# A change to a kernel

A Trainium2 kernel in raw Bass. Each change is traced through the code before it is run; then its result is given, and at the end why.

## The inputs

The reference program's inputs, by name, type and shape:

~~~text
L0_attn_x: float32 [2, 1024, 128]
L0_attn_w_qkv: float32 [128, 384]
L0_attn_w_out: float32 [128, 128]
L0_attn_head_scales: float32 [8]
L0_ffn_norm1_w: float32 [128]
L0_ffn_norm2_w: float32 [128]
L0_ffn_Wq: float32 [128, 128]
L0_ffn_Wdkv: float32 [64, 128]
L0_ffn_Wuk: float32 [128, 64]
L0_ffn_Wuv: float32 [128, 64]
L0_ffn_Wo: float32 [128, 128]
L0_ffn_ln_g: float32 [64]
L0_ffn_ln_b: float32 [64]
L0_ffn_gate_w: float32 [4, 128]
L0_ffn_gate_b: float32 [4]
L0_ffn_W1: float32 [4, 512, 128]
L0_ffn_b1: float32 [4, 512]
L0_ffn_W2: float32 [4, 128, 512]
L0_ffn_b2: float32 [4, 128]
~~~

## The kernel

This version passes the check below. Parts that the changes do not touch are left out, as marked.

~~~python
import struct
from contextlib import ExitStack
import numpy as np
import concourse.bass as bass
from concourse.bass import IndirectOffsetOnAxis
from concourse import mybir
F32 = mybir.dt.float32
BF16 = mybir.dt.bfloat16
I32 = mybir.dt.int32
ALU = mybir.AluOpType
ACT = mybir.ActivationFunctionType
AX_X = mybir.AxisListType.X
P = 128
B, T, C = 2, 1024, 128
NT = B * T // P
TB = T // P
NB = B * T // 512
HG = 4
VW = 32
E, HID = 4, 512
HC = HID // P
LAT = 64
SLOTS = 3
# ... lines 24 to 34 left out
        self.groups = B * self.gb
        self.gw = HG * hd
        self.kprod = len(products) * hd
PRODUCTS = [(0, 0), (0, 1), (1, 0), (1, 1), (0, 2), (2, 0)]
ATT = [Attention(0, 16, PRODUCTS, 16 ** -0.5), Attention(1, 8, PRODUCTS, 8 ** -0.5)]
HALF = P // 2
MAXIMA = 3
# ... lines 42 to 44 left out
HALVED = range(ATT[0].groups + 1)
SORTED = [(0, (0, 1))]
DENSE = [(b, i) for b in range(B) for i in range(2) if not any(b == sb and i in si for sb, si in SORTED)]
def tokens_of(s):
    b, blocks = SORTED[s]
    return [TB * b + 4 * i + t for i in blocks for t in range(4)]
# ... lines 51 to 64 left out
END = [max(s for s in range(NS) if STEPS[s][0] == qb) for qb in range(T // 512)]
# ... lines 66 to 71 left out
UNITS = exp_units()
NU = len(UNITS)
LAST_UNIT = [max(v for v in range(NU) if UNITS[v][0] == s) for s in range(NS)]
# ... lines 75 to 91 left out
MOST = {"scores": 2, "row maxima": 2, "turns": 2, "side": 3}
# ... lines 93 to 97 left out
def attention():
    out = []
    total = HG * sum(st[3] for st in STEPS)
    for F in range(NF):
        passed, done = 0, {}
        for v, (st, _, nh) in enumerate(UNITS):
            out.append((F + passed / total, ("scores", F, v)))
            passed += 2 * nh * STEPS[st][3]
            done[st] = F + passed / total
        for st in range(NS):
            if STEPS[st][4]:
                out.append((done[st], ("mask", F, st)))
            out.append((done[st], ("pv", F, st)))
            if st in END:
                q = END.index(st)
                out += [(done[st], ("evac", F, q)), (done[st], ("turn", F, q))]
    return out
MAX_AHEAD, MAX_LENGTH = 1.2, 0.9
def maxima_steps():
    out = []
    for F in range(NF):
        first = F - (MAX_AHEAD if F else 1.0)
        for u in range(NX):
            out.append((first + MAX_LENGTH * u / NX, ("max", F, u)))
        for q in ((0, 1) if F == 0 else (2,)):
            pos = first + MAX_LENGTH * (NX0 / NX if (F, q) == (0, 0) else 1)
            out += [(pos, (kind, F, q)) for kind in ("combine", "turnmax", "rows")]
# ... lines 125 to 157 left out
def by_rows(s):
    n, J = len(tokens_of(s)), rows_of_tiles(s)
    out = [("rank", s), ("places", s)] + [("scatter", s, t) for t in range(n)]
# ... lines 161 to 164 left out
    out += [("collect", s, t) for t in range(n)]
    return out + [("collected", SORTED[s][0], i) for i in SORTED[s][1]]
READER = {"rank": "places", "row_turn": "row_feat", "tile_hidden": "tile_relu", "tile_out": "tile_sum", "feed": "feat", "y": "residual", "latent": "lat_copy", "lat_turn": "lat_feat", "v_proj": "v_out",
          "gate": "pick", "hidden": "relu", "expert": "pick_up"}
def spread(steps, first, last):
# ... lines 170 to 175 stand in the diff
        out.extend((pos, stream, s) for pos, s in steps)
    for b in range(B):
        for i in range(2):
            add(("first", b, i), spread(before_first(b, i), *FIRST[b][i]))
            add(("before", b, i), spread(between(b, i), *BETWEEN[b][i]))
            add(("after", b, i), spread(ready(b, i), *READY[b][i]))
            if (b, i) in DENSE:
                add("result", spread(experts(b, i), *EXPERTS[b][i]))
            add("result", spread(results(b, i), *RESULTS[b][i]))
    for s in range(len(SORTED)):
# ... lines 186 to 192 stand in the diff
    add("once", [(F - 2, ("ones", F)) for F in range(ATT[0].groups, ATT[0].groups + SLOTS)])
    return out
FIRST = [[(-2.0, -1.5), (-1.6, -1.1)], [(-0.5, 0.0), (-0.1, 0.4)]]
BETWEEN = [[(1.2, 1.21), (2.0, 2.01)], [(3.4, 4.9), (4.1, 5.6)]]
READY = [[(7.4, 7.9), (8.1, 8.4)], [(11.4, 11.6), (12.1, 12.2)]]
# ... lines 198 to 200 left out
OWN_LANE = {"evac": "out of banks", "turn": "out of banks", "combine": "row maxima", "turnmax": "row maxima",
            "rows": "row maxima", "proj": "projections", "rotate": "projections", "rotated": "projections",
            "v_proj": "values", "v_out": "values"}
OWN_LANE |= {kind: kind for kind in (
    "scatter", "sorted", "row_turn", "row_feat", "bring", "tile_hidden", "tile_relu", "tile_out", "tile_sum", "tile_store",
    "collect", "rank_made", "hidden", "relu", "expert", "pick_up", "x1", "x12", "scores", "pv", "mask", "copy_v", "quiet",
                                     "pads", "ones", "halves", "weights", "moe_weights", "b2_parts", "partners")}
def lane(stream, step):
    kind = step[0]
    if kind in ("max", "load"):
        return step[:4] if kind == "load" else step[:2]
# ... lines 212 to 216 left out
PE, DVE, ACTE, POOL, SP = "pe", "dve", "act", "pool", "sp"
HOP = 0.07
AFTER_ISSUE = {PE: 0.17, DVE: 0.0, ACTE: 0.0, POOL: 0.0, SP: 2.2}
URGENT = 0.6
FEED, BACKLOG = 0.2, 2.0
SP_IDLE = 5.0
COSTS = {"rank": (PE, 0.7), "places": (DVE, 2.8), "scatter": (POOL, 1.27), "sorted": (SP, 0.4),
         "bring": (POOL, 1.1), "row_turn": (PE, 0.2), "row_feat": (ACTE, 0.3), "tile_hidden": (PE, 1.3), "tile_relu": (ACTE, 1.2), "tile_out": (PE, 1.4),
# ... lines 225 to 231 stand in the diff
         "hat": (POOL, 1.3), "x12": (POOL, 1.3), "gate": (PE, 0.95), "pick": (DVE, 2.1), "hidden": (PE, 1.0),
         "relu": (ACTE, 0.6), "expert": (PE, 1.15), "pick_up": (DVE, 1.4), "layer_norm": (DVE, 1.4), "out": (SP, 0.5),
         "copy_v": (POOL, 0.66), "pads": (POOL, 3.6), "ones": (POOL, 4.0), "halves": (POOL, 1.7), "weights": (SP, 5.2), "moe_weights": (SP, 1.1),
         "partners": (POOL, 2.4), "quiet": (PE, 0.0)}
def costs(step):
    kind = step[0]
    if kind == "scores":
# ... lines 239 to 241 left out
        return [(PE, rounds * (cols / 2400 + 0.03)), (ACTE, 0.17 + 2 * cols / 1180)]
    if kind == "max":
# ... lines 244 to 246 left out
        return [(PE, rounds * ((masked + nh * w) / 2400 + 0.03)), (DVE, 0.15 + 2 * nh * w / 960)]
    if kind == "pv":
        return [(PE, 0.16 + 0.00165 * STEPS[step[2]][3])]
    if kind == "turn":
        return [(PE, 0.6), (DVE, 0.65)]
    if kind == "turnmax":
        return [(PE, 0.12), (DVE, 1.25)]
    if kind == "load":
        queue = POOL if step[1:3] == (0, 1) else SP
        return [(queue, 0.55 * len(PRODUCTS) if queue == POOL else 0.34 * len(PRODUCTS) * (1 + GROUPS[step[1]][0].n))]
    if kind == "b2_parts":
        return [(DVE, 3.0), (SP, 1.2)]
    if kind == "r1":
        return [(DVE, 0.7) if step[1] < 8 else (POOL, 1.17)]
    if kind == "lo":
        return [(DVE, 0.7) if step[1] < 4 else (POOL, 1.17)]
    if kind == "root" and step[4] == 0:
        return [(DVE, 0.4 if step[1] == "x1" else 0.2)]
    if kind == "root" and step[1] in ("x1", "latent"):
        return [(DVE, 0.95)]
    if kind == "expert" and step[4] == 0:
        return [(PE, 1.45)]
    return [COSTS[kind]]
START = {PE: 5.0, DVE: 6.5, ACTE: 1.0, POOL: 6.4, SP: 4.5}
# ... lines 271 to 274 left out
def needs(step):
    kind, *a = step
    last_group = lambda n, b: ATT[0].groups * n + ATT[n].gb * (b + 1) - 1
# ... lines 278 to 307 left out
        return [("v_proj", *a)] + [("copy_v", last_group(0, a[1]))] * a[0]
    if kind == "copy_v":
        at, g = GROUPS[a[0]]
        return [("v_out", at.n, g // at.gb, i) for i in range(2)] + [("pv", a[0] - VSLOTS, NS - 1)] * (a[0] >= VSLOTS)
    if kind == "load":
        F, k, half = a
# ... lines 314 to 320 stand in the diff
    if kind == "max":
        F, u = a
        half = (u >= NX0) if F in HALVED else 2
        out = [("load", F, k, h) for k in range(2) for h in ((0, 1) if half is True else (int(half),))]
        return out + [("pads", F)] * (F < SLOTS) + [("halves",)] * (F == ATT[0].groups)
    if kind == "combine":
        return []
    if kind == "turnmax":
        return [("combine", *a)]
    if kind == "rows":
        return [("turnmax", *a)]
    if kind == "scores":
        F, v = a
        if F == 0:
            return [("rows", 0, int(UNITS[v][0] > END[0]))]
        return [("rows", F, 2)]
    if kind == "mask":
        return [("scores", a[0], LAST_UNIT[a[1]])]
    if kind == "pv":
        F, st = a
        out = [("mask", F, st) if STEPS[st][4] else ("scores", F, LAST_UNIT[st]), ("copy_v", F)]
        if st in [min(s for s in range(NS) if STEPS[s][0] == q) for q in range(2)]:
            before = (F, 0) if st > END[0] else (F - 1, 1)
            out += [("evac", *before)] * (before[0] >= 0)
        return out
    if kind == "evac":
        return [("pv", a[0], END[a[1]])]
    if kind == "turn":
        return [("evac", *a)]
# ... lines 350 to 405 left out
    if kind == "b2_parts":
        return [("weights",), ("store", 5), ("rows", 1, 2)]
    if kind == "partners":
        return [("weights",)]
    if kind == "weights":
        return [("rows", 0, 1)]
    if kind == "moe_weights":
        return [("rows", 2, 2)]
    if kind == "quiet":
        return [("turn", NF - 1, 1)]
    if kind == "rank_made":
        return [("rows", 1, 2)]
    if kind == "collected":
        return [("collect", sorted_set(*a), t) for t in range(len(tokens_of(sorted_set(*a))))] + [("x12", *a)]
# ... lines 420 to 424 left out
SORTED_KINDS = {"places", "scatter", "sorted", "row_turn", "row_feat", "bring", "tile_hidden", "tile_relu", "tile_out",
# ... lines 426 to 429 left out
    before = lambda what, k: [(what, s, j - k)] * (j >= k)
# ... lines 431 to 435 left out
        return [("places", s), ("lo", 15), ("moe_weights",)] + before("tile_hidden", 2)
# ... lines 437 to 468 left out
def order(wanted):
# ... lines 470 to 532 left out
    while any(lanes.values()):
        best = []
        for name, waiting in lanes.items():
# ... lines 536 to 538 left out
            if at is not None:
                best.append((at[0], waiting[0][0], name, 0, at[1]))
# ... lines 541 to 589 left out
def plan():
    nth, turn_of, seen = {}, {}, {}
    for s in SCHEDULE:
# ... lines 593 to 595 left out
        nth[s] = seen[kind]
        if kind == "feed" and s[1][:3] == "att":
            assert ("turn", ATT[0].groups * int(s[1][3]) + ATT[int(s[1][3])].gb * (s[2] + 1) - 1, s[3]) in nth, s
# ... lines 599 to 603 left out
def nth(*step):
    return NTH[step]
def build(nc, a, out):
    ctx = ExitStack()
    with ctx:
        def sb(name, shape, dt=F32):
            return ctx.enter_context(nc.sbuf_tensor(name, shape, dt))
        def sem(name):
            return ctx.enter_context(nc.semaphore(name))
# ... lines 613 to 635 left out
        cos = sb("cos", [P, T])
        sin = sb("sin", [P, T])
# ... lines 638 to 644 left out
        xn = sb("xn", [P, NT, C])
        feat = sb("feat", [P, B * T])
# ... lines 647 to 653 left out
        vall = sb("vall", [P, B * T])
# ... lines 655 to 666 left out
        qs = sb("qs", [P, SLOTS, HG * T], BF16)
        ks = sb("ks", [P, SLOTS, HG, T], BF16)
# ... lines 669 to 672 left out
        mparts = sb("mparts", [P, SLOTS, HG, TB, 2])
        nmax = sb("nmax", [P, SLOTS + 1, HG * TB])
        nrow = sb("nrow", [HG * TB, 2, P])
        nparts = sb("nparts", [HG * TB, SLOTS + 1, 3, P], BF16)
# ... lines 677 to 688 left out
        place = sb("place", [P, TB, E])
# ... lines 690 to 692 left out
        expert_of = sb("expert_of", [P, TB + E - 1], I32)
        scr = [[nc.dram_tensor(f"scr{n}{k}", [3, B, C, T], BF16, kind="Internal").ap() for k in "qk"]
# ... lines 695 to 697 left out
        done = {k: sem("done_" + k) for k in STEP_KINDS if k not in (
            "scores", "max", "store", "load", "rows", "out", "quiet", "weights", "moe_weights", "scatter", "sorted", "tile_store", "collect", "turn", "turnmax",
            "b2_parts", "combine")}
        x_in = [sem(f"x_in{n}") for n in range(NB)]
        wqkv_in, geo_in, w_in, cs_in, moe_in, b2_in = (
# ... lines 703 to 709 stand in the diff
        wk_made, b2_split, b2_moved = sem("wk_made"), sem("b2_split"), sem("b2_moved")
        scored, exped = sem("scored"), sem("exped")
        given, taken = sem("given"), sem("taken")
        combined = sem("combined")
        ns_hi, ns_mid, np_ready = sem("ns_hi"), sem("ns_mid"), sem("np_ready")
        rc_done = sem("rc_done")
        stored = [sem(f"stored{i}") for i in range(PARTS)]
        qk_in = [[sem(f"qk_in{i}{j}") for j in range(2)] for i in range(SLOTS)]
        k_first = [sem(f"k_first{j}") for j in range(2)]
        rows_first, rows_in, out_done = sem("rows_first"), sem("rows_in"), sem("out_done")
        block = ctx.enter_context(nc.Block())
        def queries(F, more, h, lo, n):
            at = GROUPS[F][0]
            if at.n == 0:
                first = HG * 512 * (lo // 512) + h * 512 + lo % 512
                return qs[0:P - MAXIMA + more, F % SLOTS, first:first + n]
            base, first = HALF * (h // 2), h % 2 * T + lo
            return qs[base:base + HALF - MAXIMA + more, F % SLOTS, first:first + n]
        def keys(F, more, h, lo, n):
            at = GROUPS[F][0]
            if at.n == 0:
                return ks[0:P - MAXIMA + more, F % SLOTS, h, lo:lo + n]
            base = HALF * (h // 2)
            return ks[base:base + HALF - MAXIMA + more, F % SLOTS, h % 2, lo:lo + n]
        def loaded(F, i):
# ... lines 735 to 741 stand in the diff
        def stored_value(M):
            return 16 * (M // PARTS + 1)
        def scores_at(F, v):
            s, _, nh = UNITS[v]
            first = BANK_OF["scores", F, v]
# ... lines 747 to 753 left out
        def by_group(at, b):
            return vall[:, b * T:(b + 1) * T].rearrange("p (g i w) -> p g i w", g=at.gb, i=TB)
        def root_rows(of, t):
            rows = {"x1": slice(0, 2), "result": slice(0, 1), "latent": slice(1, 2), "rms1": slice(1, 2)}[of]
            return (rstd[:, rows.start + k:rows.stop + k, t] for k in (0, 2, 4))
# ... lines 759 to 764 left out
        def columns(b, i):
            return slice(b * T + i * 512, b * T + i * 512 + 512)
        def load(queue, F, k, half):
            at, g = GROUPS[F]
            for i in ((half,), (half,), (0, 1))[half]:
                M = block_of(at.n, g // at.gb, k, i)
# ... lines 771 to 773 left out
            elif F >= SLOTS:
                queue.wait_ge(scored, (F - SLOTS + 1) * NU)
            cols = (slice(0, T // 2), slice(T // 2, T), slice(0, T))[half]
            for j, pair in enumerate(at.products):
                src = scr[at.n][k][pair[k]].rearrange("b c t -> (b c) t")[g * at.gw:(g + 1) * at.gw, cols]
                if at.n == 1:
                    for pair_of in range(2):
                        first = HALF * pair_of + j * at.hd
                        to = (qs, ks)[k][first:first + at.hd, F % SLOTS]
                        to = (to[:, 0:2 * T].rearrange("p (h t) -> p h t", h=2) if k == 0 else to[:, 0:2, :])[:, :, cols]
                        heads = src[pair_of * at.gw // 2:(pair_of + 1) * at.gw // 2, :]
                        queue.dma_start(to, heads.rearrange("(h d) t -> d h t", d=at.hd)).then_inc(qk_in[F % SLOTS][half % 2], 16)
                    continue
                part = slice(j * at.hd, (j + 1) * at.hd)
                if k == 1:
                    to = ks[part, F % SLOTS, :, cols]
                else:
                    to = qs[part, F % SLOTS, (slice(0, HG * 512), slice(HG * 512, HG * T), slice(0, HG * T))[half]]
                    to = to.rearrange("p (h t) -> p h t", h=HG)
                queue.dma_start(to, src.rearrange("(h d) t -> d h t", d=at.hd)).then_inc(
                    k_first[half] if (F, k) == (0, 1) else qk_in[F % SLOTS][half % 2], 16)
        @block.sync
        def _(sp):
            x_view = a["x"].rearrange("b (t p) c -> p (b t) c", p=P)
            for n in range(NB):
                sp.dma_start(x0[:, 4 * n:4 * n + 4, :], x_view[:, 4 * n:4 * n + 4, :]).then_inc(x_in[n], 16)
                if n == 0:
                    sp.dma_start(w_qkv[:, :], a["w_qkv"]).then_inc(wqkv_in, 16)
                    sp.dma_start(hs[:, :], a["hs"]).then_inc(geo_in, 16)
                    sp.dma_start(sign[:, :, :], a["sign"].rearrange("p (h j) -> p h j", j=3)).then_inc(geo_in, 16)
            def weights():
                for dst, src in [(w_out[:, :], "w_out"), (wq2[:, 0, :], "WqT"), (wdkv[:, :], "WdkvT"),
# ... lines 806 to 809 left out
                    sp.dma_start(dst, a[src]).then_inc(w_in, 16)
                sp.dma_start(b2, a["b2"]).then_inc(b2_in, 16)
                sp.dma_start(cos[:, :], a["cos"]).then_inc(cs_in, 16)
                sp.dma_start(sin[:, :], a["sin"]).then_inc(cs_in, 16)
            def moe_weights():
                for dst, src in [(w1[:, :], "W1T"), (w2[:, :, :], "W2T"), (b1[:, :], "b1T")]:
                    sp.dma_start(dst, a[src]).then_inc(moe_in, 16)
                sp.dma_start(numbers[:, :], a["numbers"]).then_inc(rows_set, 16)
                any_rows = a["x"].rearrange("b t c -> (b t) c")[0:P * (TB + E - 1), :]
# ... lines 819 to 825 stand in the diff
            def tile_store(s, j):
                sp.wait_ge(done["tile_sum"], nth("tile_sum", s, j))
                sp.dma_start(rows_out[j * P:(j + 1) * P, :], tile_y[:, j % 2, :]).then_inc(y_stored[j % 2], 16)
            def move_b2():
                sp.wait_ge(b2_split, 3)
                for p in range(3):
                    sp.dma_start(b2p[p:p + 1, :], b2s[:, p, :]).then_inc(b2_moved, 16)
            def store(M):
                n, b, k, i = split_block(M)
                sp.wait_ge(done["lo"], nth("lo", M))
                dst = scr[n][k][:, b, :, i * 512:(i + 1) * 512]
                sp.dma_start(dst.rearrange("a c t -> c a t"), parts[:, M % PARTS, :, :]).then_inc(stored[M % PARTS], 16)
            def rows(F, q):
                n, place, nth_split = maxima_of(F, q)
                sp.wait_ge(np_ready, nth_split)
                cols = (slice(0, HG * 512), slice(HG * 512, HG * T), slice(0, HG * T))[q]
# ... lines 842 to 851 stand in the diff
                        to = to.rearrange("a (c x) -> a c x", c=2)
                    sp.dma_start(to, src).then_inc(rows_in if q else rows_first, 16)
            o_view = out.rearrange("b (t p) c -> p (b t) c", p=P)
            for kind, *args in SCHEDULE:
                if kind == "store":
                    store(*args)
                elif kind == "load" and args[:2] != [0, 1]:
                    load(sp, *args)
                elif kind == "rows":
                    rows(*args)
# ... lines 862 to 871 left out
                elif kind == "out":
                    b, i = args
                    sp.wait_ge(done["layer_norm"], nth("layer_norm", 2, b, i))
                    sp.dma_start(tiles(o_view, b, i), tiles(xn, b, i)).then_inc(out_done, 16)
            sp.wait_ge(out_done, 16 * NB)
        @block.gpsimd
        def _(pool):
# ... lines 879 to 899 left out
            def halves_of(slot, part, n):
                return (ks[part, slot, :, :].rearrange("p h t -> p (h t)")[:, 0:n].bitcast(F32),
                        qs[part, slot, 0:n].bitcast(F32))
            def pads(slot):
                pool.wait_ge(*before)
                keys32, queries32 = halves_of(slot, slice(96, P), HG * T)
# ... lines 906 to 908 left out
            def halves():
# ... lines 910 to 913 left out
                for first, base in ((0, HALF), (HALF, 0)):
                    part = slice(first, first + HALF)
# ... lines 916 to 920 left out
            def partners():
                pool.wait_ge(w_in, 16 * 12)
                half = ATT[1].hd // 2
                for w in (wq2, wuk):
                    own = w[:, 0, :].rearrange("p (h d) -> p h d", d=2 * half)
                    pair = w[:, 1, :].rearrange("p (h d) -> p h d", d=2 * half)
                    pool.tensor_scalar(pair[:, :, 0:half], own[:, :, half:2 * half], -1.0, None, ALU.mult).then_inc(done["partners"], 1)
                    pool.tensor_copy(pair[:, :, half:2 * half], own[:, :, 0:half]).then_inc(done["partners"], 1)
            def ones(F):
                pool.wait_ge(scored, (F - SLOTS + 1) * NU)
                pool.wait_ge(*before)
                for first in (32, HALF + 32):
                    keys32, queries32 = halves_of(F % SLOTS, slice(first, first + 32), 2 * T)
# ... lines 934 to 945 left out
            def mask(F, s):
                p = pr[:, s % PSLOTS, :, 0:P]
                pool.wait_ge(exped, nth("scores", F, LAST_UNIT[s]))
                pool.affine_select(out=p, in_=p, compare_op=ALU.is_ge, fill=0.0, base=0,
                                   pattern=[[0, HG], [1, P]], channel_multiplier=-1).then_inc(done["mask"], 1)
# ... lines 951 to 955 left out
                pool.memset(first_tile[:, :], 0.0).then_inc(order_made, 1)
                pool.wait_ge(order_made, 4)
                pool.affine_select(out=below[:, :], in_=below[:, :], compare_op=ALU.is_ge, fill=0.0,
                                   base=-1, pattern=[[1, P]], channel_multiplier=-1).then_inc(done["rank_made"], 1)
            def scatter(s, t):
# ... lines 961 to 970 stand in the diff
                if j >= 2:
                    pool.wait_ge(done["tile_hidden"], nth("tile_hidden", s, j - 2))
                e = pool.value_load(expert_of[0:1, j:j + 1], min_val=0, max_val=E - 1)
                pool.tensor_copy(cos[:, j % 2 * HID:(j % 2 + 1) * HID], w1[:, bass.ds(e * HID, HID)]).then_inc(done["bring"], 1)
            def collect(s, t):
# ... lines 976 to 979 left out
                pool.indirect_dma_start(xn[:, tokens_of(s)[t], :], None, rows_out[:, :],
                                        IndirectOffsetOnAxis(ap=place_of[:, t:t + 1], axis=0)).then_inc(collected_in[t // 4], 16)
            for step in SCHEDULE:
                kind, *args = step
                if kind == "load" and args[:2] == [0, 1]:
                    load(pool, *args)
# ... lines 986 to 1008 left out
                elif kind == "mask":
                    mask(*args)
                elif kind == "rotated":
                    M, = args
# ... lines 1013 to 1015 left out
                    pool.tensor_tensor(rope[:, 2, :], rope[:, 0, :], rope[:, 1, :], ALU.add).then_inc(done["rotated"], 1)
                elif kind == "r1" and args[0] >= 8:
                    M, = args
# ... lines 1019 to 1022 left out
                elif kind == "lo" and args[0] >= 4:
                    M, = args
# ... lines 1025 to 1029 left out
                elif kind == "x1":
                    b, i = args
                    pool.wait_ge(done["root"], nth("root", "x1", b, (i,), 1))
                    for t in range(TB * b + 4 * i, TB * b + 4 * i + 4):
                        last = pool.tensor_scalar(x1[:, t, :], xn[:, t, :], mv[:, t, 0:1], rstd[:, 2, t:t + 1],
                                                  ALU.subtract, ALU.mult)
                    last.then_inc(done["x1"], 1)
                elif kind == "hat":
# ... lines 1038 to 1041 left out
                    pool.tensor_tensor(tiles(xn, b, i), tiles(x0, b, i),
                                       rstd[:, 3, t0:t0 + 4].unsqueeze(2).broadcast_to([P, 4, C]),
                                       ALU.mult).then_inc(done["hat"], 1)
                elif kind == "x12":
                    b, i = args
                    pool.wait_ge(done["hat"], nth("hat", b, i))
                    pool.tensor_tensor(tiles(x0, b, i), tiles(x0, b, i), tiles(x1, b, i), ALU.add).then_inc(done["x12"], 1)
# ... lines 1049 to 1052 left out
        def _(pe):
            def wait_bank(*step):
                for reader in FREED_BY.get(step, ()):
                    if reader[0] == "scores":
# ... lines 1057 to 1061 left out
            def maxima(F, u):
# ... lines 1063 to 1066 left out
                if u == MAX_ORDER[F][NX0] and F in HALVED:
                    pe.wait_ge(qk_in[F % SLOTS][1], loaded(F, 1))
                    if F == 0:
                        pe.wait_ge(k_first[1], 16 * len(ATT[0].products))
                if u == MAX_ORDER[F][0]:
                    if ("pads", F) in NTH:
                        pe.wait_ge(done["pads"], 2 * nth("pads", F))
                    pe.wait_ge(qk_in[F % SLOTS][0], loaded(F, 0))
                    if F == 0:
                        pe.wait_ge(k_first[0], 16 * len(ATT[0].products))
                    if F == ATT[0].groups:
# ... lines 1078 to 1099 left out
            def scores(F, v):
                st, h0, nh = UNITS[v]
                qb, j, lo, n, _ = STEPS[st]
                wait_bank("scores", F, v)
                if F == 0 and UNITS[v] == (END[0] + 1, 0, 1):
                    pe.wait_ge(rows_in, 48)
                if v == 0:
                    if F:
                        pe.wait_ge(rows_in, rows_value(F))
# ... lines 1109 to 1117 left out
            def weigh(F, st):
# ... lines 1119 to 1122 left out
                if j == 4 * qb and (F or qb):
                    pe.wait_ge(done["evac"], nth("evac", F, qb) - 1)
                pe.wait_ge(exped, nth("scores", F, LAST_UNIT[st]))
                if diagonal:
                    pe.wait_ge(done["mask"], nth("mask", F, st))
# ... lines 1128 to 1132 left out
            def turn(F, q):
                pe.wait_ge(done["evac"], nth("evac", F, q))
# ... lines 1135 to 1139 left out
            def turn_max(F, q):
                n, place, nth_split = maxima_of(F, q)
                pe.wait_ge(combined, nth_split)
                wait_bank("turnmax", F, q)
                pe.transpose(turn_bank("turnmax", F, q)[0:n, 0:P], nmax[:, place, 0:n], ident[:, :]).then_inc(given, 1)
# ... lines 1145 to 1164 left out
            def project(M, half):
# ... lines 1166 to 1175 left out
                else:
                    pe.wait_ge(done["lat_feat"], nth("lat_feat", b, i))
                    weight, src = wuk[:, half, :], latT[:, i * 512:(i + 1) * 512]
                wait_bank("proj", M, half)
                pe.matmul(side("proj", M, half), weight, src, start=True, stop=True).then_inc(done["proj"], 1)
# ... lines 1181 to 1200 left out
            for step in SCHEDULE:
# ... lines 1202 to 1204 left out
                elif kind == "scores":
                    scores(*args)
# ... lines 1207 to 1254 left out
                elif kind == "rank":
                    s, = args
                    b, blocks = SORTED[s]
                    n = len(tokens_of(s))
# ... lines 1259 to 1273 left out
                elif kind == "tile_hidden":
# ... lines 1275 to 1277 left out
                    if j == 0:
                        pe.wait_ge(done["places"], nth("places", s))
                    pe.wait_ge(done["bring"], nth("bring", s, j))
                    for c in range(HC):
                        first = j % 2 * HID + c * P
                        last = pe.matmul(side(*step)[:, c * P:(c + 1) * P], cos[:, first:first + P], tile_x[:, j % 2, :],
                                         start=True, stop=True)
# ... lines 1285 to 1293 stand in the diff
                    for c in range(HC):
                        last = pe.matmul(side(*step)[:, 0:C], tile_hid[:, j % 2, c, :], flat[:, bass.ds(e * HID + c * C, C)],
                                         start=False, stop=c == HC - 1, skip_group_check=True)
                    last.then_inc(done["tile_out"], 1)
                elif kind == "quiet":
                    pe.wait_ge(exped, NF * NU)
                    pe.wait_ge(done["evac"], NF * 2)
                    pe.wait_ge(taken, len(TURN_OF))
        @block.scalar
        def _(act):
            act.preload_act_table_set("natural_log_exp_and_others")
            for step in SCHEDULE:
                kind, *args = step
                if kind == "scores":
# ... lines 1308 to 1311 left out
                    act.wait_ge(scored, nth("scores", F, v))
# ... lines 1313 to 1315 left out
                elif kind == "evac":
                    F, q = args
                    act.wait_ge(done["pv"], nth("pv", F, END[q]))
                    act.copy(ot[:, q, :], ps[:, PVB, :]).then_inc(done["evac"], 1)
# ... lines 1320 to 1328 left out
                elif kind == "hi":
                    M, = args
# ... lines 1331 to 1339 left out
                elif kind == "mid":
                    M, = args
                    act.wait_ge(done["r1"], nth("r1", M))
                    act.copy(parts[:, M % PARTS, 1, :], rest[:, M % 2, :]).then_inc(done["mid"], 1)
                elif kind == "v_out":
                    n, b, i = args
                    at = ATT[n]
                    act.wait_ge(done["v_proj"], nth("v_proj", n, b, i))
                    if n == 1:
                        F = ATT[0].gb * (b + 1) - 1
# ... lines 1350 to 1363 left out
                elif kind == "row_feat":
                    s, j = args
                    act.wait_ge(done["row_turn"], nth("row_turn", s, j))
                    if j >= 2:
                        act.wait_ge(done["tile_hidden"], nth("tile_hidden", s, j - 2))
                    act.activation(tile_x[:, j % 2, :], side("row_turn", s, j)[:, 0:P], ACT.Identity,
# ... lines 1370 to 1379 stand in the diff
                    last.then_inc(done["tile_relu"], 1)
                elif kind == "power":
                    of, b, blocks = args
                    t = slice(TB * b + 4 * blocks[0], TB * b + 4 * blocks[-1] + 4)
                    v, y, h = root_rows(of, t)
# ... lines 1385 to 1388 left out
                elif kind == "hat0":
                    b, i = args
                    act.wait_ge(done["root"], nth("root", "x1", b, (i,), 1))
                    for t in range(TB * b + 4 * i, TB * b + 4 * i + 4):
                        last = act.activation(x0[:, t, :], xn[:, t, :], ACT.Identity, scale=rstd[:, 3, t:t + 1],
# ... lines 1394 to 1420 left out
        def _(dve):
# ... lines 1422 to 1426 left out
            def combine(F, q):
                n, place, _ = maxima_of(F, q)
# ... lines 1429 to 1431 left out
                to = nmax[:, place, 0:n]
                if q == 2 and GROUPS[F][0].n == 0:
                    for half in range(2):
                        ins = dve.tensor_reduce(to[:, 16 * half:16 * half + 16].rearrange("p (h i) -> p h i", h=HG),
                                                mparts[:, F % SLOTS, :, 4 * half:4 * half + 4, :], AX_X, ALU.max, negate=True)
                    ins.then_inc(combined, 1)
                else:
                    dve.tensor_reduce(to.rearrange("p (h i) -> p h i", h=HG), mparts[:, F % SLOTS, :, tiles_of, :],
                                      AX_X, ALU.max, negate=True).then_inc(combined, 1)
            def split_max(F, q):
                n, place, nth_split = maxima_of(F, q)
                index = TURN_OF["turnmax", F, q]
                src, np = turn_bank("turnmax", F, q)[0:n, 0:P], nparts[0:n, place, :, :]
# ... lines 1445 to 1468 left out
            def inverse_root(of, b, blocks, part):
                t = slice(TB * b + 4 * blocks[0], TB * b + 4 * blocks[-1] + 4)
                v, y, h = root_rows(of, t)
                if part == 0:
                    if of == "rms1":
                        dve.wait_ge(done["square_sum"], nth("square_sum", b, blocks[-1]))
                        ins = dve.tensor_scalar(rstd[:, 1, t], rstd[:, 5, t], 1.0 / C, RMS_EPS, ALU.mult, ALU.add)
                    elif of == "latent":
                        dve.wait_ge(done["lat_moments"], nth("lat_moments", b, blocks[-1]))
                        ins = dve.tensor_scalar(rstd[:, 1, t], lat_mv[:, t, 1], 1.0, LN_EPS, ALU.mult, ALU.add)
                    else:
                        dve.wait_ge(done["moments"], nth("moments", 0 if of == "x1" else 2, b, blocks[-1]))
                        if of == "x1":
                            link(dve.tensor_scalar(rstd[:, 1, t], mv[:, t, 1], 1.0 + RMS_EPS, LN_EPS * RMS_EPS, ALU.mult, ALU.add))
                        ins = dve.tensor_scalar(rstd[:, 0, t], mv[:, t, 1], 1.0, LN_EPS, ALU.mult, ALU.add)
# ... lines 1484 to 1524 left out
            def places(s):
# ... lines 1526 to 1545 left out
                dve.tensor_copy(expert_of[:, 0:J], summed[:, 0:J]).then_inc(done["places"], 1)
# ... lines 1547 to 1556 left out
            dve.tensor_tensor(wk3, first3, geo[:, :, :], ALU.add).then_inc(wk_made, 1)
            for step in SCHEDULE:
# ... lines 1559 to 1575 left out
                elif kind == "r1" and args[0] < 8:
                    M, = args
# ... lines 1578 to 1582 left out
                elif kind == "lo" and args[0] < 4:
                    M, = args
# ... lines 1585 to 1587 left out
                elif kind == "residual":
# ... lines 1589 to 1593 left out
                    dve.tensor_tensor(tiles(to, b, i), tiles(x, b, i), side("y", n, b, i).rearrange("p (t c) -> p t c", c=C),
                                      ALU.add).then_inc(done["residual"], 1)
                elif kind == "moments":
# ... lines 1597 to 1603 left out
                    moments(lambda t: xn[:, t, :], mv, range(t0, t0 + 4)).then_inc(done["moments"], 1)
# ... lines 1605 to 1611 left out
                elif kind == "square_sum":
# ... lines 1613 to 1615 left out
                    dve.tensor_reduce(rstd[:, 5, t0:t0 + 4], feat[:, columns(b, i)].rearrange("p (t c) -> p t c", c=C),
                                      AX_X, ALU.add).then_inc(done["square_sum"], 1)
# ... lines 1618 to 1624 left out
                elif kind == "rotate":
                    M, half = args
# ... lines 1627 to 1631 left out
                    dve.wait_ge(done["proj"], nth("proj", M, half))
# ... lines 1633 to 1647 left out
                elif kind == "collected":
                    b, i = args
                    dve.wait_ge(collected_in[i], 16 * 4)
                    dve.wait_ge(done["x12"], nth("x12", b, i))
                    dve.tensor_tensor(tiles(xn, b, i), tiles(xn, b, i), tiles(x0, b, i), ALU.add).then_inc(done["collected"], 1)
# ... lines 1653 to 1665 left out
def shape_constants():
    half = ATT[1].hd // 2
# ... lines 1668 to 1701 left out
~~~

## The check

Each version is built for the chip and then run in the instruction-level simulator with its race detector on. The run must end, and the outputs must be finite and agree with the reference within bounds. A version can fail by a data race, a semaphore race, a deadlock, NaN or inf, wrong values, a read of memory that it has not written, or a refusal by the build. The simulator fills memory that was never written with NaN and refuses most reads of bytes that still belong to an earlier tile.

## Change 1, to the kernel above

~~~diff
--- before.py
+++ after.py
@@ -170,6 +170,7 @@
     return [(first + (last - first) * k / len(steps), s) for k, s in enumerate(steps)]
 def halves_of_load(F):
     return (0, 1) if F in HALVED else (2,)
+LOADED_AHEAD = 1.9
 def wanted():
     out = [(pos, "attention", s) for pos, s in attention() + maxima_steps()]
     def add(stream, steps):
@@ -186,7 +187,7 @@
         add("rows", spread(by_rows(s), *BY_ROWS[s]))
     for F in range(NF):
         for half in halves_of_load(F):
-            add("loads", [(max(-1.05, F - 1.9) + 0.01 * half, ("load", F, k, half)) for k in range(2)])
+            add("loads", [(max(-1.05, F - LOADED_AHEAD) + 0.01 * half, ("load", F, k, half)) for k in range(2)])
     add("loads", [(F - 0.5, ("copy_v", F)) for F in range(NF)])
     add("once", [(0.05, ("weights",)), (1.1, ("b2_parts",)), (1.05, ("partners",)), (1.2, ("halves",)), (1.5, ("moe_weights",)), (1.3, ("rank_made",)),
                  (-1.99, ("pads", 0)), (-1.98, ("pads", 1)), (-0.62, ("pads", 2)), (NF + 0.9, ("quiet",))])
@@ -225,7 +226,7 @@
          "tile_sum": (DVE, 0.35), "tile_store": (SP, 0.4), "collect": (POOL, 1.27), "collected": (DVE, 0.7), "rank_made": (POOL, 1.2),
          "feed": (PE, 0.58), "feat": (ACTE, 0.6), "proj": (PE, 0.87), "rotate": (DVE, 0.7), "rotated": (POOL, 1.27),
          "hi": (ACTE, 0.62), "mid": (ACTE, 0.63), "store": (SP, 0.42), "v_proj": (PE, 1.14), "v_out": (ACTE, 0.6),
-         "combine": (DVE, 0.3), "rows": (SP, 1.0), "mask": (POOL, 0.64), "evac": (ACTE, 0.6), "y": (PE, 1.14),
+         "combine": (DVE, 0.3), "rows": (SP, 1.6), "mask": (POOL, 0.64), "evac": (ACTE, 0.6), "y": (PE, 1.14),
          "residual": (DVE, 0.7), "moments": (DVE, 1.85), "root": (DVE, 0.63), "power": (ACTE, 0.55), "hat0": (ACTE, 1.2), "x1": (POOL, 1.7),
          "latent": (PE, 0.97), "lat_copy": (ACTE, 0.38), "lat_moments": (DVE, 1.55), "lat_norm": (ACTE, 1.1),
          "lat_turn": (PE, 0.58), "lat_feat": (ACTE, 0.6), "square": (ACTE, 0.62), "square_sum": (DVE, 0.7),
@@ -314,7 +315,7 @@
         at, g = GROUPS[F]
         out = [("store", block_of(at.n, g // at.gb, k, i)) for i in ((half,), (half,), (0, 1))[half]]
         if F >= SLOTS:
-            out.append(("scores", F - SLOTS, NU - 1))
+            out += [("scores", F - SLOTS, NU - 1), ("rows", F - SLOTS + 1, 2)]
         return out + [("ones", F)] * (at.n == 1 and F < ATT[0].groups + SLOTS)
     if kind == "ones":
         return [("scores", a[0] - SLOTS, NU - 1)]
@@ -703,7 +704,7 @@
             sem(n) for n in ("wqkv_in", "geo_in", "w_in", "cs_in", "moe_in", "b2_in"))
         made, logs = sem("made"), sem("logs")
         order_made, rows_set = sem("order_made"), sem("rows_set")
-        scattered, collected_in = sem("scattered"), [sem(f"collected_in{i}") for i in range(2)]
+        scattered, collected_in = [sem(f"scattered{i}") for i in range(2)], [sem(f"collected_in{i}") for i in range(2)]
         sorted_in = [sem(f"sorted_in{p}") for p in range(-(-(TB + E - 1) // PIECES))]
         y_stored = [sem(f"y_stored{k}") for k in range(2)]
         dchain, gchain = sem("dchain"), sem("gchain")
@@ -735,7 +736,7 @@
             return sum((16, 32, 64)[(G > 0) + (GROUPS[G][0].n == 1)] * len(PRODUCTS) for G in range(F % SLOTS, F + 1, SLOTS)
                        if i == 0 or G in HALVED)
         def rows_value(F):
-            return 48 * (F + 1) + 48 * max(0, F + 1 - ATT[0].groups)
+            return 48 * (F + 1)
         def maxima_of(F, q):
             cols, place = (HG * TB, F % SLOTS) if q == 2 else (HG * TB // 2, (SLOTS, 0)[q])
             return cols, place, F + 1 + (q > 0)
@@ -819,7 +820,8 @@
                 sp.dma_start(rows_in_order[:, :], any_rows).then_inc(rows_set, 16)
             def sorted_rows(s, p):
                 j = slice(PIECES * p, min(PIECES * p + PIECES, rows_of_tiles(s)))
-                sp.wait_ge(scattered, 16 * len(tokens_of(s)))
+                for n in range(2):
+                    sp.wait_ge(scattered[n], 16 * len(tokens_of(s)) // 2)
                 if p == 0:
                     sp.wait_ge(done["lo"], nth("lo", 15))
                 sp.dma_start(xs[:, j, :], rows_in_order.rearrange("(j p) c -> p j c", p=P)[:, j, :]).then_inc(sorted_in[p], 16)
@@ -842,10 +844,8 @@
                 at = GROUPS[F][0]
                 for p in range(3):
                     if at.n == 1:
-                        for pair_of in range(2):
-                            row = HALF * (pair_of + 1) - MAXIMA + p
-                            sp.dma_start(qs[row:row + 1, F % SLOTS, 0:2 * T],
-                                         nparts[2 * TB * pair_of:2 * TB * (pair_of + 1), place, p, :]).then_inc(rows_in, 16)
+                        row = HALF - MAXIMA + p
+                        sp.dma_start(qs[row:row + HALF + 1:HALF, F % SLOTS, 0:2 * T], nparts[0:n, place, p, :]).then_inc(rows_in, 16)
                         continue
                     to, src = qs[P - MAXIMA + p:P - MAXIMA + p + 1, F % SLOTS, cols], nparts[0:n, place, p, :]
                     if q == 2:
@@ -961,10 +961,12 @@
                 if t == 0:
                     pool.wait_ge(rows_set, 32)
                     pool.wait_ge(done["places"], nth("places", s))
+                if t >= 2:
+                    pool.wait_ge(scattered[t % 2], 16 * (t // 2))
                 b, blocks = SORTED[s]
                 pool.wait_ge(done["hat"], nth("hat", b, blocks[t // 4]))
                 pool.indirect_dma_start(rows_in_order[:, :], IndirectOffsetOnAxis(ap=place_of[:, t:t + 1], axis=0),
-                                        xn[:, tokens_of(s)[t], :], None).then_inc(scattered, 16)
+                                        xn[:, tokens_of(s)[t], :], None).then_inc(scattered[t % 2], 16)
             def bring(s, j):
                 pool.wait_ge(done["places"], nth("places", s))
                 pool.wait_ge(done["rotate"], nth("rotate", 15, 1))
@@ -1285,9 +1287,9 @@
                     last.then_inc(done["tile_hidden"], 1)
                 elif kind == "tile_out":
                     s, j = args
+                    e = pe.value_load(expert_of[0:1, j:j + 1], min_val=0, max_val=E - 1)
                     pe.wait_ge(done["tile_relu"], nth("tile_relu", s, j))
                     wait_bank(*step)
-                    e = pe.value_load(expert_of[0:1, j:j + 1], min_val=0, max_val=E - 1)
                     pe.matmul(side(*step)[:, 0:C], ones3[0:3, :], b2p[0:3, bass.ds(e * C, C)], start=True, stop=False,
                               skip_group_check=True)
                     flat = w2[:, :, :].rearrange("p k c -> p (k c)")
@@ -1370,10 +1372,12 @@
                                    scale=norm_w[:, 1:2]).then_inc(done["row_feat"], 1)
                 elif kind == "tile_relu":
                     s, j = args
+                    if j == 0:
+                        act.wait_ge(done["places"], nth("places", s))
+                    e = act.value_load(expert_of[0:1, j:j + 1], min_val=0, max_val=E - 1)
                     act.wait_ge(done["tile_hidden"], nth("tile_hidden", s, j))
                     if j >= 2:
                         act.wait_ge(done["tile_out"], nth("tile_out", s, j - 2))
-                    e = act.value_load(expert_of[0:1, j:j + 1], min_val=0, max_val=E - 1)
                     for c in range(HC):
                         last = act.activation(tile_hid[:, j % 2, c, :], side("tile_hidden", s, j)[:, c * P:(c + 1) * P], ACT.Relu,
                                               bias=b1[:, bass.ds(e * HC + c, 1)])
~~~

### Trace

1. The hunks in order.
 - `LOADED_AHEAD = 1.9` replaces the literal 1.9 in the load positions.
 - The planning cost of `rows` goes from 1.0 to 1.6.
 - `needs` of a load with F >= SLOTS gains `("rows", F - SLOTS + 1, 2)`.
 - `scattered` becomes two semaphores.
 - `rows_value` becomes `48 * (F + 1)`.
 - `sorted_rows` waits on both `scattered` semaphores.
 - `rows` of the second attention writes two partitions of `qs` with one DMA per p.
 - `scatter` gains a wait for t >= 2 and increments by parity.
 - `tile_out` reads its expert number before its waits, on PE.
 - `tile_relu` does so on ACT, behind a new wait on `places` at j == 0.

2. Loads. `max(-1.05, F - LOADED_AHEAD)` gives the same numbers: F=0 gives -1.05 and F=3 gives 1.1. The name is defined at module level, ahead of `wanted()`. Nothing changes here.

3. Does the new need name a step that exists, and can it close a cycle? For F=3 it names `("rows", 1, 2)`, for F=4 `("rows", 2, 2)`, for the last `("rows", NF-3, 2)`. `maxima_steps` creates q=2 for every F except 0, and F - SLOTS + 1 is at least 1, so each exists. `rows` F-2 needs `turnmax`, `combine` and the maxima of F-2, which need the loads of F-2. These need the scores of F-5 and the rows of F-4. The indices only fall, so no need leads back to load F. The wanted positions agree: for F=4, rows 2 are wanted near 2-1.2+0.9 = 1.7 and the load at 2.1.

4. Can the runtime block on SP because of this order? SP issues `rows` F-2, waiting on `np_ready`, before a load F, which waits for `scored >= (F-2)*NU`. The rows need maxima from data in slot (F-2)%3, not slot F%3. They do not wait for load F. The added need puts rows F-2 ahead of the load instead of possibly behind it, which removes a way for SP to hold them back. The 1.6 may move steps in SCHEDULE. The body of `order` is left out, so the new order itself cannot be read; the printed `nth` waits follow whatever order results.

5. `scattered`. `tokens_of(0)` has 2 blocks of 4, so t runs 0..7. Parity 0 gets t=0,2,4,6 and parity 1 gets t=1,3,5,7. Totals are 64 each. SP waits `16 * 8 // 2` = 64 on each, which is the full count of both.
 At t=2 Pool waits `scattered[0] >= 16`; only t=0 has been issued on it. At t=3 it waits `scattered[1] >= 16`, from t=1 alone. At t=4 it waits 32, from t=0 and t=2. At t=7 it waits 48, from t=1, 3, 5.
 Could a later DMA's partial increments fill an earlier wait? The Trainium skill's DMA page warns that two DMAs in flight sharing a semaphore can do this. Here t+2 is issued only after t on the same semaphore has reached its full count, so at most one is in flight per semaphore. No mixed increments meet a wait.
 Can Pool hang there? The descriptors of t-2 are generated by an earlier instruction on Pool, and that DMA waits on nothing later. SORTED has one set, so counts start from zero only once.

6. `rows_value`. For F=0, q=0 goes to `rows_first` (3 x 16) and q=1 to `rows_in` (48), so `rows_in` is 48 = 48*(0+1). F=1 with q=2 adds 3 x 16, making 96 = `rows_value(1)`. In the second attention, each F formerly added 6 x 16 = 96, which explains the removed term; now the loop `for p in range(3)` issues one DMA each, adding 48. The first such F, `ATT[0].groups`, therefore reaches 48*(groups+1), and the last 48*NF. Formula and increments agree. The fixed `pe.wait_ge(rows_in, 48)` for F=0 still holds.

7. Can rows of F and F+1 share `rows_in` in flight? Rows F+1 need `turnmax` F+1 on PE, wanted near F+0.7, whereas scores of F start near F with the wait `rows_value(F)`. With PE issuing scores F first, rows F have landed before the transpose that leads to rows F+1. The exact merge is in left-out lines, and the new cost could shift it; the 0.7 of a group is a wide distance against 0.6 µs. No printed line shows an overlap.

8. The strided destination. `row = HALF - MAXIMA + p` gives 61, 62, 63. `qs[row:row + HALF + 1:HALF]` for p=0 is 61:126:64, partitions 61 and 125; for p=2 it is 63:128:64, partitions 63 and 127. The old code wrote `HALF * (pair_of + 1) - MAXIMA + p`: 61 and 125 for p=0. The same partitions result, with stop 128 inside P.
 The destination is [2, 2048] bf16, 4096 elements. The source `nparts[0:n, place, p, :]` with n = HG*TB = 32 is [32, 128], also 4096. Read row by row, source rows 0..15 fill partition 61 and 16..31 fill 125, as the old slices 0:16 and 16:32 did. For q=2, `maxima_of` gives place = F % SLOTS.
 Is a step of 64 partitions legal? The compute-engine rule of one row per step does not govern a DMA. The skill's DMA page faults an SBUF pattern whose non-leading dim steps partitions; here the partition step is in dim 0, and the later dim stays within 2048 elements of the row. Unequal shapes of equal count were already moved by the old [1, 2048] from [16, 128]. Slowest dims are 2 and 32, so k=2, and the semaphore still reaches 16. Whether the builder's slicing takes a step on dim 0 is not printed, and remains a small risk.

9. Does the pattern touch bytes others use? Second-attention loads fill 0..47 and 64..111 (6 products of 8). Maxima matmuls read `base + HALF - MAXIMA`, ending at 61 and 125 exclusive. Even if 61..125 were taken as one box, rows F follow `np_ready`, after maxima F, which waited `loaded(F, 0)`. Load F+3 waits `scored` through F, whose scores waited for these rows. Both sides are ordered.

10. PE `value_load`. `expert_of` is written by `dve.tensor_copy(...).then_inc(done["places"], 1)`. PE waits for `places` in `tile_hidden` j=0. `tile_out` 0 needs `tile_relu` 0, which needs that `tile_hidden`, so it follows on PE's queue. For j=5 or the last tile the wait has long been passed. The later reads of `b2p`, `tile_hid` and `w2` keep their waits ahead of them. The read of entry j stays within J tiles.

11. ACT `value_load`. At j=0 the new `act.wait_ge(done["places"], ...)` stands before the read. Later j follow in ACT order, and nothing printed rewrites `expert_of`, with one sorted set. Can the early wait hang? `places` is on DVE and does not depend on `tile_relu`; `tile_hidden` already required it. The PSUM read and the `tile_hid` write still follow the waits on `tile_hidden` and `tile_out` j-2. The register e serves only the `bias` slice, whose `e * HC + c` is unchanged.

12. Space and names: no tensor grows; one semaphore is added. The semaphore total cannot be formed, as STEP_KINDS is left out, but one more is small against the 256 on the core, of which some are reserved. Every printed use of `scattered` is indexed.

13. Weighing. The riskiest new access is the two-partition DMA into `qs`; `rows_value(F)` = 48*(F+1), waited on by the scores, closes its order, and its row-by-row element order matches the old one. The remaining doubt is the builder's view of the stepped slice and the order produced by the new cost. No fault follows from the printed lines, so the forecast is that the check passes.

Verdict before the run: it passes the check (chance of passing: 84 in 100).

### Result

The version passed the check.

## Why change 1 passed

A near version failed with a semaphore race:

~~~text
SemaphoreRace: Pool (I-994) waits for semaphore $168 scattered >= 16, which can be met by Pool (I-952) (incremented it to 16) and also by Pool (I-974) (incremented it to 32): on hardware the wait may pass after either.
~~~

From that version to this one:

~~~diff
--- before.py
+++ after.py
@@ -316,5 +316,5 @@
         out = [("store", block_of(at.n, g // at.gb, k, i)) for i in ((half,), (half,), (0, 1))[half]]
         if F >= SLOTS:
-            out.append(("scores", F - SLOTS, NU - 1))
+            out += [("scores", F - SLOTS, NU - 1), ("rows", F - SLOTS + 1, 2)]
         return out + [("ones", F)] * (at.n == 1 and F < ATT[0].groups + SLOTS)
     if kind == "ones":
@@ -705,5 +705,5 @@
         made, logs = sem("made"), sem("logs")
         order_made, rows_set = sem("order_made"), sem("rows_set")
-        scattered, collected_in = sem("scattered"), [sem(f"collected_in{i}") for i in range(2)]
+        scattered, collected_in = [sem(f"scattered{i}") for i in range(2)], [sem(f"collected_in{i}") for i in range(2)]
         sorted_in = [sem(f"sorted_in{p}") for p in range(-(-(TB + E - 1) // PIECES))]
         y_stored = [sem(f"y_stored{k}") for k in range(2)]
@@ -821,5 +821,6 @@
             def sorted_rows(s, p):
                 j = slice(PIECES * p, min(PIECES * p + PIECES, rows_of_tiles(s)))
-                sp.wait_ge(scattered, 16 * len(tokens_of(s)))
+                for n in range(2):
+                    sp.wait_ge(scattered[n], 16 * len(tokens_of(s)) // 2)
                 if p == 0:
                     sp.wait_ge(done["lo"], nth("lo", 15))
@@ -962,9 +963,9 @@
                     pool.wait_ge(done["places"], nth("places", s))
                 if t >= 2:
-                    pool.wait_ge(scattered, 16 * (t - 1))
+                    pool.wait_ge(scattered[t % 2], 16 * (t // 2))
                 b, blocks = SORTED[s]
                 pool.wait_ge(done["hat"], nth("hat", b, blocks[t // 4]))
                 pool.indirect_dma_start(rows_in_order[:, :], IndirectOffsetOnAxis(ap=place_of[:, t:t + 1], axis=0),
-                                        xn[:, tokens_of(s)[t], :], None).then_inc(scattered, 16)
+                                        xn[:, tokens_of(s)[t], :], None).then_inc(scattered[t % 2], 16)
             def bring(s, j):
                 pool.wait_ge(done["places"], nth("places", s))
~~~

The place that could most easily have broken is the throttle in `scatter`. The rule, for DMAs in flight on one semaphore: a wait for a partial count holds only if each increment that it does not count is ordered after the wait or after the increments that it counts. The message shows a breach of it, and the DMA page gives the reason, since two DMAs in flight on one semaphore can fill each other's count.

In the near version every scatter increments the single `scattered`, and the wait is `16 * (t - 1)`. At t=2 it asks for 16 while t=0 and t=1 are both in flight, and either can supply it. The message shows this: `scattered >= 16` can be met by I-952 and also by I-974. These are likely the scatters t=0 and t=1, and I-994 likely the t=2 instruction carrying the wait.

This version keeps `.then_inc(scattered[t % 2], 16)` with `pool.wait_ge(scattered[t % 2], 16 * (t // 2))`. At t=2 only t=0 has incremented `scattered[0]`; at t=7 the wait for 48 needs all of t=1, 3 and 5. Scatter t goes out only after t-2 is complete, so each semaphore has one DMA in flight. `sorted_rows` waits for 64 on both, the full total. The kernel before the change had one semaphore too, but its only printed wait was for the full total, `16 * len(tokens_of(s))` = 128, which every scatter must meet.

The trace in hindsight. The forecast was right. Step 5 decided it: one scatter in flight per parity, waits 16, 16, 32, 32, 48, 48 for t=2 to 7, and 64 on each for SP. The pass settles for the checker the doubts of step 8 (the `row:row + HALF + 1:HALF` slice and the unequal shapes) and of steps 4 and 7 (the order made with the 1.6 cost); it settles nothing for a chip. Steps 4 and 7 rested on the left-out `order`, and step 12 on the left-out STEP_KINDS. Step 8 leaned on the page's dim-0 rule for DMA.

To carry over. When a throttle wait for a partial count is added on DMAs that share a semaphore, list which DMAs are in flight at that wait; if more than one can supply the count, the wait names none, so check that each increment the wait does not count is ordered after the wait or after those it counts; one in flight per semaphore is one way.
